# A change to a kernel

A Trainium2 kernel in raw Bass. Each change is traced through the code before it is run; then its result is given, and at the end why.

## The inputs

The reference program's inputs, by name, type and shape:

~~~text
x: float32 [1024, 512]
src: int32 [17408]
dst: int32 [17408]
edge_attr_20: float32 [17408, 20]
edge_attr_3: float32 [17408, 3]
edge_type_4: int32 [17408]
edge_weight: float32 [17408]
L0_gnn_weight: float32 [512, 512]
L0_ffn_Wq: float32 [512, 1024]
L0_ffn_bq: float32 [1024]
L0_ffn_keys: float32 [8, 2, 256, 64]
L0_ffn_w_down: float32 [65536, 512]
L0_ffn_w_up: float32 [65536, 512]
L1_gnn_W_self: float32 [512, 512]
L1_gnn_b_self: float32 [512]
L1_gnn_W_rel: float32 [4, 512, 512]
L1_gnn_b_rel: float32 [4, 512]
L1_gnn_ln1_g: float32 [512]
L1_gnn_ln1_b: float32 [512]
L1_gnn_ln2_g: float32 [512]
L1_gnn_ln2_b: float32 [512]
L1_gnn_W_ffn1: float32 [512, 1024]
L1_gnn_b_ffn1: float32 [1024]
L1_gnn_W_ffn2: float32 [1024, 512]
L1_gnn_b_ffn2: float32 [512]
L1_ffn_gate_w: float32 [8, 512]
L1_ffn_w1: float32 [8, 512, 32]
L1_ffn_b1: float32 [8, 32]
L1_ffn_w2: float32 [8, 32, 512]
L1_ffn_b2: float32 [8, 512]
L2_gnn_W_in2f_s: float32 [128, 128]
L2_gnn_W_in2f_v: float32 [128, 128]
L2_gnn_Wf1: float32 [20, 128]
L2_gnn_bf1: float32 [128]
L2_gnn_Wf2: float32 [128, 768]
L2_gnn_bf2: float32 [768]
L2_gnn_W1_s: float32 [256, 128]
L2_gnn_W1_v: float32 [256, 128]
L2_gnn_W2_s: float32 [128, 128]
L2_gnn_W2_v: float32 [128, 128]
L2_ffn_Wr: float32 [512, 8]
L2_ffn_W1: float32 [8, 512, 32]
L2_ffn_b1: float32 [8, 32]
L2_ffn_W2: float32 [8, 32, 512]
L2_ffn_b2: float32 [8, 512]
L3_gnn_W: float32 [1024, 512]
L3_gnn_b: float32 [512]
L3_ffn_Wg: float32 [512, 16]
L3_ffn_bg: float32 [16]
L3_ffn_We: float32 [16, 512, 512]
L3_ffn_be: float32 [16, 512]
~~~

## The kernel

This version passes the check below. Parts that the changes do not touch are left out, as marked.

~~~python
from contextlib import ExitStack
import math
# ... lines 3 to 8 stand in the diff
ACT = mybir.ActivationFunctionType
AX_X = mybir.AxisListType.X
P = 128
N = 1024
D = 512
NT = N // P
DC = D // P
E = 17408
EP = E // P
CH = EP + NT
SLOTS = CH * P
RS = 32
RD = 4
S_RBF, S_U, S_W, S_LO, S_OTHER = 0, 20, 23, 24, 25
D_W, D_LO, D_OTHER, D_TYPED = 0, 1, 2, 3
RBF = 20
EPS = 1e-5
ROWS = 16
PART = 4
FREED = 2
DEEP = 16
RING = 8
GROUP = EP // NT
KNOWN = 8
LEAD = 4
class Stage:
    def __init__(self, nc, tag):
        self.nc, self.tag, self.ctx, self.sems = nc, tag, ExitStack(), []
    def __enter__(self):
        return self
    def __exit__(self, *e):
        self.ctx.close()
        if self.sems:
            self.nc.clear_and_free_semaphores(self.sems)
            self.nc.all_engine_barrier(sem_only=True)
        return False
    def sb(self, name, shape, dt=F32):
        return self.ctx.enter_context(self.nc.sbuf_tensor(f"{self.tag}_{name}", shape, dt))
    def ps(self, name, shape=(P, D)):
        return self.ctx.enter_context(self.nc.psum_tensor(f"{self.tag}_{name}", list(shape), F32))
    def sem(self, name):
        self.sems.append(self.nc.alloc_semaphore(f"{self.tag}_{name}"))
        return self.sems[-1]
class Landings:
    def __init__(self, ctx, nc):
        self.sems = [ctx.enter_context(nc.semaphore(f"landed{k}")) for k in range(ROWS)]
        self.counts = [0] * ROWS
        self.scattered = [ctx.enter_context(nc.semaphore(f"scattered{u}")) for u in range(2)]
# ... lines 57 to 61 left out
class Shared:
    def __init__(self, nc, ctx):
        def sb(name, shape, dt=F32):
            return ctx.enter_context(nc.sbuf_tensor(name, shape, dt))
# ... lines 66 to 71 left out
        self.ones = sb("ones", [P, P])
        self.before = sb("before", [P, P])
# ... lines 74 to 86 left out
def make_constants(nc, c):
    with Stage(nc, "setup") as s:
        filled, made, bounded = s.sem("filled"), s.sem("made"), s.sem("bounded")
        with nc.Block() as block:
            @block.vector
            def _(dve):
                dve.memset(c.eps[:], EPS)
                dve.memset(c.ones[:], 1.0).then_inc(filled, 1)
# ... lines 95 to 97 left out
            def _(pool):
# ... lines 99 to 103 left out
                pool.affine_select(out=c.before[:], in_=c.ones[:], compare_op=ALU.is_gt, fill=0.0,
# ... lines 105 to 110 left out
def bin_edges(nc, c, a, loose_s):
    with Stage(nc, "bin") as s:
# ... lines 113 to 135 left out
        earlier, all_of = s.ps("earlier", [P, 2 * NT]), s.ps("all_of", [P, 2 * NT])
        keys_in, fields_in, padded = s.sem("keys_in"), s.sem("fields_in"), s.sem("padded")
        chain, counted, summed = s.sem("chain"), s.sem("counted"), s.sem("summed")
        cleared, x_in, squared, rooted = s.sem("cleared"), s.sem("x_in"), s.sem("squared"), s.sem("rooted")
        with nc.Block() as block:
# ... lines 141 to 161 left out
            def _(dve):
# ... lines 163 to 174 left out
                dve.sem_inc(cleared, 1)
# ... lines 176 to 182 left out
                link(dve.tensor_tensor(square[:], r, r, ALU.mult))
# ... lines 184 to 186 left out
                dve.scalar_tensor_tensor(out=rec_d[:, :, D_TYPED].bitcast(I32), in0=typ[:], scalar=float(N),
                                         in1=keys[:, 0, :], op0=ALU.mult, op1=ALU.add)
# ... lines 189 to 202 left out
                dve.tensor_tensor(r, r, length[:].unsqueeze(2).to_broadcast([P, EP, 3]), ALU.mult)
# ... lines 204 to 212 left out
                link(dve.tensor_tensor(shift[:], ends[:], chunks[:], ALU.subtract))
                link(dve.tensor_scalar(shift[:], shift[:], float(P), -1.0, ALU.mult, ALU.add))
                link(dve.tensor_tensor(shift[:].rearrange("p k b -> p (k b)"),
                                       shift[:].rearrange("p k b -> p (k b)"), earlier[:], ALU.add))
                for k in range(2):
                    for b in range(NT):
                        last = dve.scalar_tensor_tensor(out=rank[:, k, b, :], in0=rank[:, k, b, :],
                                                        scalar=shift[:, k, b:b + 1], in1=member[:, k, b, :],
                                                        op0=ALU.add, op1=ALU.mult)
# ... lines 222 to 229 left out
                dve.scalar_tensor_tensor(out=c.slot[:], in0=slot_i[:], scalar=float(CH), in1=chunk_i[:],
                                         op0=ALU.mult, op1=ALU.add)
# ... lines 232 to 244 left out
            def _(pe):
                pe.wait_ge(counted, 1)
                pe.matmul(earlier[:], c.before[:], total[:], start=True, stop=True)
                pe.matmul(all_of[:], c.ones[:], total[:], start=True, stop=True).then_inc(summed, 1)
class Scatter:
    def __init__(self, nc, c, s, order, loose, table, words):
# ... lines 251 to 254 left out
        self.copied, self.sent = s.sem("copied"), s.sem("sent")
    def copy(self, pool, g, u, first=False):
        if not first:
            pool.wait_ge(self.c.landings.scattered[u], self.base + (g - u) * (GROUP * 8))
        pool.tensor_copy(self.at[u][:], self.c.slot[:, self.order, bass.ds(g * GROUP, GROUP)])\
            .then_inc(self.copied, 1)
        pool.tensor_copy(self.recs[u][:], self.loose[:, bass.ds(g * GROUP, GROUP), :]).then_inc(self.copied, 1)
    def send(self, pool, g, u, columns):
        pool.wait_ge(self.copied, g * 2 + 2)
        pool.sem_inc(self.sent, 1)
# ... lines 265 to 267 left out
    def finish(self, pool, done):
        for u in range(2):
            pool.wait_ge(self.c.landings.scattered[u], self.base + EP // 2 * 16)
        pool.sem_inc(done, 1)
def norm(nc, c, tag, src, dst, affine=None, turned=None, columns=None, rows=None, residual=False, scatter=None):
    columns = columns or [slice(k * P, (k + 1) * P) for k in range(DC)]
    with Stage(nc, tag) as s:
# ... lines 275 to 280 left out
        stat, moment, rooted, inverted, centred, scaled, shifted, added = (s.sem(n) for n in (
            "stat", "moment", "rooted", "inverted", "centred", "scaled", "shifted", "added"))
        turned_ok, taken, stored, gains_in = s.sem("turned"), s.sem("taken"), s.sem("stored"), s.sem("gains_in")
        final = shifted if affine else centred
        with nc.Block() as block:
            if scatter:
                @block.gpsimd
                def _(pool):
                    scatter.copy(pool, 0, 0, first=True)
                    scatter.send(pool, 0, 0, range(GROUP))
            @block.sync
            def _(sp):
                if affine:
                    for k in range(2):
                        sp.dma_start(gains[:, k, :], affine[k].partition_broadcast(P)).then_inc(gains_in, 16)
# ... lines 296 to 301 left out
            def _(dve):
# ... lines 303 to 310 left out
                for t in range(NT):
                    dve.tensor_scalar(dst[:, t, :], src[:, t, :], mv[:, t, 0:1], rdev[:, t:t + 1],
                                      ALU.subtract, ALU.mult).then_inc(centred, 1)
                if affine:
                    dve.wait_ge(gains_in, 32)
                    for t in range(NT):
                        dve.wait_ge(centred, t + 1)
                        dve.tensor_tensor(dst[:, t, :], dst[:, t, :], gains[:, 0, :], ALU.mult).then_inc(scaled, 1)
# ... lines 319 to 326 left out
            def _(act):
                act.wait_ge(moment, NT)
                act.activation(dev[:], mv[:, :, 1], ACT.Sqrt, bias=c.eps[:]).then_inc(rooted, 1)
                if turned is not None:
                    for t in range(NT):
                        act.wait_ge(turned_ok, t + 1)
                        act.copy(turned[:, :, t * P:(t + 1) * P],
# ... lines 334 to 344 left out
def node_tables(nc, c, tag, weights, biases, table, scatter=None):
    R = weights.shape[0]
    with Stage(nc, tag) as s:
# ... lines 348 to 351 left out
        w_in, product, biased = s.sem("w_in"), s.sem("product"), s.sem("biased")
        stored = [s.sem(f"stored{k}") for k in range(4)]
        scattered, reloaded = s.sem("scattered_ok"), s.sem("reloaded")
        work = [(r, t) for r in range(R) for t in range(NT)]
        with nc.Block() as block:
            if scatter:
                @block.gpsimd
                def _(pool):
                    scatter.copy(pool, 1, 1, first=True)
                    scatter.send(pool, 1, 1, range(GROUP))
                    with pool.Fori(1, NT // 2) as i:
                        for u in range(2):
                            scatter.copy(pool, i * 2 + u, u)
# ... lines 365 to 367 left out
            def _(sp):
                for r in range(R):
                    sp.dma_start(w[:, r], weights[r].rearrange("(k p) d -> p k d", p=P)).then_inc(w_in, 16)
                    if biases is not None:
                        sp.dma_start(bias[:, r, :], biases[r].partition_broadcast(P)).then_inc(w_in, 16)
                for i, (r, t) in enumerate(work):
                    sp.wait_ge(biased, i + 1)
# ... lines 375 to 383 left out
            def _(pe):
                pe.wait_ge(w_in, 16 * R * (2 if biases is not None else 1))
                for i, (r, t) in enumerate(work):
                    if i >= 4:
                        pe.wait_ge(biased, i - 3)
# ... lines 389 to 393 left out
            def _(dve):
                for i, (r, t) in enumerate(work):
# ... lines 396 to 398 left out
                    if biases is not None:
                        dve.tensor_tensor(row[i % 4][:], out[i % 4][:], bias[:, r, :], ALU.add).then_inc(biased, 1)
                    else:
                        dve.tensor_copy(row[i % 4][:], out[i % 4][:]).then_inc(biased, 1)
# ... lines 403 to 407 left out
def aggregate(nc, c, tag, order, rec, index, lo, weight, table, total, degree=None, clear=False):
    with Stage(nc, tag) as s:
# ... lines 410 to 416 left out
        placed, marked, summed, added = s.sem("placed"), s.sem("marked"), s.sem("summed"), s.sem("added")
        issued, chain = s.sem("issued"), s.sem("chain")
        flat = total[:, :, :].rearrange("p t d -> p (t d)")
        LOOPS = CH // DEEP
        with nc.Block() as block:
            @block.gpsimd
            def _(pool):
                with pool.Fori(0, LOOPS) as i:
                    for h in range(DEEP // LEAD):
                        first = i * DEEP + h * LEAD
                        pool.wait_ge(summed, first + LEAD)
                        pool.tensor_copy(at[h][:], rec[:, bass.ds(first, LEAD), index].bitcast(I32))\
                            .then_inc(placed, 1)
                        pool.wait_ge(placed, i * (DEEP // LEAD) + h + 1)
                        pool.sem_inc(issued, 1)
# ... lines 432 to 437 left out
            def _(dve):
                dve.sem_inc(summed, DEEP)
                if clear:
                    dve.memset(flat, 0.0).then_inc(added, LEAD)
                else:
                    dve.sem_inc(added, LEAD)
                def one_hot(chunk, j):
                    dve.wait_ge(summed, chunk + 1)
                    low = rec[:, bass.ds(chunk, 1), lo:lo + 1].rearrange("p a b -> p (a b)")
                    if weight is None:
                        dve.tensor_scalar(hot[j][:], c.iota[:, 0:P], low, None, ALU.is_equal).then_inc(marked, 1)
                    else:
                        w = rec[:, bass.ds(chunk, 1), weight:weight + 1].rearrange("p a b -> p (a b)")
                        dve.tensor_scalar(hot[j][:], c.iota[:, 0:P], low, w,
                                          ALU.is_equal, ALU.mult).then_inc(marked, 1)
# ... lines 453 to 473 left out
                if degree is not None:
                    dve.wait_ge(summed, DEEP + CH)
                    for t in range(NT):
                        dve.scalar_tensor_tensor(out=scratch[:], in0=c.tile_of[:, order, :], scalar=float(t),
                                                 in1=deg[:], op0=ALU.is_equal, op1=ALU.mult).then_inc(chain, 1)
# ... lines 479 to 482 left out
            def _(pe):
                with pe.Fori(0, LOOPS) as i:
                    for j in range(DEEP):
                        chunk = i * DEEP + j
                        pe.wait_ge(marked, chunk + 1)
                        pe.wait_ge(added, chunk + 1)
                        if degree is not None:
                            pe.matmul(deg[:, bass.ds(chunk, 1)], hot[j][:], c.ones[:, 0:1], start=True, stop=True)
# ... lines 491 to 493 left out
def relation_update(nc, c, a, agg, degree, mixed):
    with Stage(nc, "l1u") as s:
# ... lines 496 to 499 left out
        w_in, product, read, scaled, summed, chain = (s.sem(n) for n in (
            "w_in", "product", "read", "scaled", "summed", "chain"))
        with nc.Block() as block:
            @block.sync
            def _(sp):
                sp.dma_start(w[:], a["L1_gnn_W_self"].rearrange("(k p) d -> p k d", p=P)).then_inc(w_in, 16)
                sp.dma_start(bias[:], a["L1_gnn_b_self"].partition_broadcast(P)).then_inc(w_in, 16)
# ... lines 507 to 517 left out
            def _(dve):
# ... lines 519 to 523 left out
                for t in range(NT):
# ... lines 525 to 527 left out
                    dve.scalar_tensor_tensor(out=mixed[:, t, :], in0=agg[:, t, :], scalar=rdeg[:, t:t + 1],
                                             in1=mixed[:, t, :], op0=ALU.mult, op1=ALU.add).then_inc(scaled, 1)
                    dve.wait_ge(scaled, t + 1)
                    dve.tensor_tensor(mixed[:, t, :], mixed[:, t, :], c.XL[:, t, :], ALU.add).then_inc(summed, 1)
def relation_mlp(nc, c, a, x1, x1t, out_sum):
    HC = 2 * D // P
    with Stage(nc, "l1m") as s:
# ... lines 535 to 541 left out
        w1_in, w2_in, upped, active, downed, read, summed = (s.sem(n) for n in (
            "w1_in", "w2_in", "upped", "active", "downed", "read", "summed"))
        work = [(h, n) for h in range(HC) for n in range(2)]
        with nc.Block() as block:
            @block.sync
            def _(sp):
# ... lines 548 to 550 left out
                sp.dma_start(b2[:], a["L1_gnn_b_ffn2"].partition_broadcast(P)).then_inc(w2_in, 16)
# ... lines 552 to 585 left out
def expert_mix(nc, c, tag, gate_t, w1_d, b1_d, w2_d, b2_d):
    with Stage(nc, tag) as s:
# ... lines 588 to 594 left out
        w_in, upped, active, gated, downed, added = (s.sem(n) for n in (
            "w_in", "upped", "active", "gated", "downed", "added"))
        work = [(h, n) for h in range(2) for n in range(2)]
        with nc.Block() as block:
# ... lines 599 to 630 left out
            def _(dve):
                for i, (h, n) in enumerate(work):
                    dve.wait_ge(active, i + 1)
                    part = hid[:, h, n * D:(n + 1) * D]
                    dve.tensor_tensor(part, part, wide[i][:], ALU.mult).then_inc(gated, 1)
# ... lines 636 to 638 left out
def capacity_gates(nc, c, a, gate_t):
    NE, CAP = 8, math.ceil(1.25 * N / 8)
    with Stage(nc, "cg") as s:
# ... lines 642 to 653 left out
        logits, earlier, all_of = (s.ps(n, [P, NT * NE]) for n in ("logits", "earlier", "all_of"))
        turn = [s.ps(f"turn{k}", [NE, D]) for k in range(2)]
        w_in, scored, cut, raised, chosen, counted, gates, turned, chain = (s.sem(n) for n in (
            "w_in", "scored", "cut", "raised", "chosen", "counted", "gates", "turned", "chain"))
        kept = s.sem("kept")
        def flat(t):
            return t[:].rearrange("p t e -> p (t e)")
        def over(t):
            return t.unsqueeze(2).to_broadcast([P, NT, NE])
        with nc.Block() as block:
# ... lines 664 to 667 left out
            def _(pe):
# ... lines 669 to 676 left out
                pe.matmul(all_of[:], c.ones[:], flat(taken), start=True, stop=True).then_inc(counted, 1)
# ... lines 678 to 686 left out
            def _(dve):
# ... lines 688 to 695 left out
                dve.tensor_tensor(probs[:], scores, over(top[:]), ALU.subtract).then_inc(cut, 1)
# ... lines 697 to 699 left out
                link(dve.tensor_tensor(probs[:], probs[:], over(sums[:]), ALU.mult))
# ... lines 701 to 707 left out
                for k in range(2):
                    last = dve.tensor_tensor(pick[:, k], c.iota[:, 0:NE].unsqueeze(1).to_broadcast([P, NT, NE]),
# ... lines 710 to 715 left out
                link(dve.tensor_tensor(gate[:], taken[:], probs[:], ALU.mult))
                link(dve.tensor_tensor(gate[:], gate[:], over(sums[:]), ALU.mult))
# ... lines 718 to 723 left out
                dve.scalar_tensor_tensor(out=flat(gate), in0=flat(place), scalar=float(CAP), in1=flat(gate),
                                         op0=ALU.is_lt, op1=ALU.mult).then_inc(gates, 1)
# ... lines 726 to 728 left out
def choice_gates(nc, c, a, gate_t):
    NE, CAP = 8, 64
    with Stage(nc, "eg") as s:
# ... lines 732 to 738 left out
        w_in, scored, cut, raised, chain = (s.sem(n) for n in ("w_in", "scored", "cut", "raised", "chain"))
        with nc.Block() as block:
# ... lines 741 to 756 left out
            def _(dve):
# ... lines 758 to 764 left out
                dve.tensor_scalar(top[:], top[:], -1.0, None, ALU.mult).then_inc(cut, 1)
# ... lines 766 to 768 left out
                link(dve.tensor_scalar(probs[:], probs[:], sums[:], None, ALU.mult))
# ... lines 770 to 773 left out
                link(dve.scalar_tensor_tensor(out=gate_t[:], in0=left[:], scalar=0.0, in1=probs[:],
                                              op0=ALU.is_lt, op1=ALU.mult))
def sage_update(nc, c, a, agg, degree):
    with Stage(nc, "l3u") as s:
# ... lines 778 to 783 left out
        w_in, mean, turned, taken, product, biased, clipped, chain = (s.sem(n) for n in (
            "w_in", "mean", "turned", "taken", "product", "biased", "clipped", "chain"))
        with nc.Block() as block:
            @block.sync
            def _(sp):
                sp.dma_start(w[:], a["L3_gnn_W"].rearrange("(k p) d -> p k d", p=P)).then_inc(w_in, 16)
                sp.dma_start(bias[:], a["L3_gnn_b"].partition_broadcast(P)).then_inc(w_in, 16)
            @block.tensor
            def _(pe):
# ... lines 793 to 800 left out
                for t in range(NT):
                    pe.wait_ge(taken, t + 1)
                    if t >= 4:
                        pe.wait_ge(biased, t - 3)
# ... lines 805 to 810 left out
            def _(act):
                for t in range(NT):
                    act.wait_ge(turned, t + 1)
                    act.copy(agg_t[:, :, t * P:(t + 1) * P],
                             turn[t % 2][:, :].rearrange("p (k n) -> p k n", k=DC)).then_inc(taken, 1)
            @block.vector
            def _(dve):
# ... lines 818 to 821 left out
                for t in range(NT):
                    dve.tensor_scalar(agg[:, t, :], agg[:, t, :], rdeg[:, t:t + 1], None, ALU.mult).then_inc(mean, 1)
                dve.wait_ge(w_in, 32)
                for t in range(NT):
                    dve.wait_ge(product, t + 1)
                    dve.wait_ge(turned, t + 1)
                    dve.tensor_tensor(agg[:, t, :], out[t % 4][:], bias[:], ALU.add).then_inc(biased, 1)
                    dve.wait_ge(biased, t + 1)
                    dve.scalar_tensor_tensor(out=c.X[:, t, :], in0=agg[:, t, :], scalar=0.0, in1=c.X[:, t, :],
                                             op0=ALU.max, op1=ALU.add).then_inc(clipped, 1)
def one_expert(nc, c, a):
    NE = 16
    with Stage(nc, "l3e") as s:
# ... lines 835 to 854 left out
        (w_in, base), = c.landings.take([DC + 1])
        g_in, spread, scored, cut, raised, picked, lined, product, biased, added, chain = (s.sem(n) for n in (
            "g_in", "spread", "scored", "cut", "raised", "picked", "lined", "product", "biased", "added",
            "chain"))
        with nc.Block() as block:
            @block.sync
            def _(sp):
                sp.dma_start(wg[:], a["L3_ffn_Wg"].rearrange("(k p) d -> p k d", p=P)).then_inc(g_in, 16)
                sp.dma_start(bg[:], a["L3_ffn_bg"].partition_broadcast(P)).then_inc(g_in, 16)
# ... lines 864 to 874 left out
            def _(pe):
# ... lines 876 to 881 left out
                for t in range(NT):
                    if t >= 4:
                        pe.wait_ge(biased, t - 3)
# ... lines 885 to 893 left out
            def _(dve):
# ... lines 895 to 900 left out
                link(dve.tensor_scalar(mean[:], mean[:], 1.0 / N, None, ALU.mult))
                dve.tensor_copy(mean_w[:], mean[:].unsqueeze(2).to_broadcast([P, DC, P])).then_inc(spread, 1)
# ... lines 903 to 905 left out
                dve.tensor_scalar(low[:], top[:, 0:1], -1.0, None, ALU.mult).then_inc(cut, 1)
# ... lines 907 to 910 left out
                link(dve.tensor_scalar(which[:], which[:], float(D), None, ALU.mult))
# ... lines 912 to 917 left out
                for t in range(NT):
                    dve.wait_ge(product, t + 1)
                    dve.tensor_tensor(c.XL[:, t, :], out[t % 4][:], bias[:], ALU.add).then_inc(biased, 1)
                    dve.wait_ge(biased, t + 1)
                    dve.scalar_tensor_tensor(out=c.X[:, t, :], in0=c.XL[:, t, :], scalar=gate[:], in1=c.X[:, t, :],
                                             op0=ALU.mult, op1=ALU.add).then_inc(added, 1)
HEADS, NKEYS, TOPK = 8, 256, 8
BANKS = 4
def memory_queries(nc, c, a, q):
    with Stage(nc, "m0q") as s:
# ... lines 928 to 930 left out
        w_in, product, biased = s.sem("w_in"), s.sem("product"), s.sem("biased")
        work = [(h, n) for h in range(HEADS) for n in range(2)]
        with nc.Block() as block:
# ... lines 934 to 938 left out
            def _(pe):
                pe.wait_ge(w_in, 32)
                for i, (h, n) in enumerate(work):
                    if i >= 4:
                        pe.wait_ge(biased, i - 3)
# ... lines 944 to 948 left out
            def _(act):
                act.wait_ge(w_in, 32)
                for i, (h, n) in enumerate(work):
                    act.wait_ge(product, i + 1)
                    act.activation(q[:, h, n * D:(n + 1) * D], out[i % 4][:], ACT.Identity,
                                   bias=bias[:, h:h + 1]).then_inc(biased, 1)
def memory_lookup(nc, c, a, q):
    with Stage(nc, "m0") as s:
# ... lines 957 to 977 left out
        keys_in, queried, scored, maxed, ranked = (s.sem(n) for n in ("keys_in", "queried", "scored", "maxed", "ranked"))
        steps, indexed, issued, shifted, raised = (s.sem(n) for n in ("steps", "indexed", "issued", "shifted", "raised"))
        dotted, valued, spread, used, added = (s.sem(n) for n in ("dotted", "valued", "spread", "used", "added"))
        waited, scattered, reloaded = s.sem("waited"), s.sem("scattered_ok"), s.sem("reloaded")
# ... lines 982 to 988 left out
        def over_tiles(engine, tile, before=None):
# ... lines 990 to 994 left out
        with nc.Block() as block:
# ... lines 996 to 1002 left out
            def _(act):
                def place_queries(T, p):
                    act.wait_ge(scored, T * PAIRS + p + 1)
                    for h in (2 * p, 2 * p + 1):
                        act.copy(query[h % BANKS][:], q[:, h, bass.ds(T * P, P)]).then_inc(queried, 1)
# ... lines 1008 to 1018 left out
                def tile(T, u, more):
                    for h in range(HEADS):
                        if more and h < PAIRS:
                            place_queries(T + 1, h)
                        spread_values(T, h)
                        if more and h == PAIRS + 1:
# ... lines 1025 to 1030 left out
            def _(pe):
# ... lines 1032 to 1048 left out
                def tile(T, u, more):
                    for h in range(HEADS):
                        if more and h < PAIRS:
# ... lines 1052 to 1058 left out
            def _(pool):
                def tile(T, u, more):
                    pool.wait_ge(indexed, T + 1)
                    pool.sem_inc(issued, 1)
                    scatter.copy(pool, T, u)
                    for h in range(HEADS):
                        scatter.send(pool, T, u, range(GROUP)[3 * h:3 * h + 3])
                        for first in range(0, TOPK, FREED):
                            pool.wait_ge(used, (T * HEADS + h) * TOPK + first + FREED)
                            pool.sem_inc(issued, 1)
# ... lines 1069 to 1077 left out
            def _(dve):
                dve.sem_inc(scored, 2)
                dve.sem_inc(ranked, 2)
                dve.sem_inc(spread, ROWS)
                dve.sem_inc(used, ROWS)
                dve.sem_inc(added, 2)
                def rank(T, p):
                    heads = [(h, k) for h in (2 * p, 2 * p + 1) for k in range(2)]
                    dve.wait_ge(scored, 2 + T * PAIRS + p + 1)
                    dve.sem_inc(waited, 1)
# ... lines 1088 to 1091 left out
                    dve.sem_inc(waited, 1)
# ... lines 1093 to 1095 left out
                def choose(T, u):
# ... lines 1097 to 1104 left out
                    link(dve.tensor_tensor(pairs[:], vals[:, :, 0, :].unsqueeze(3).to_broadcast(full),
                                           vals[:, :, 1, :].unsqueeze(2).to_broadcast(full), ALU.add))
                    dve.sem_inc(waited, 1)
# ... lines 1108 to 1110 left out
                    dve.sem_inc(waited, 1)
# ... lines 1112 to 1118 left out
                    dve.tensor_tensor(score[:], score[:], norms[:].unsqueeze(2).to_broadcast([P, HEADS, TOPK]),
                                      ALU.subtract).then_inc(shifted, 1)
                    link(dve.tensor_copy(half_no[:], half_at[:]))
                    wide = [P, 2 * HEADS * TOPK, TOPK]
                    link(dve.tensor_tensor(same[:].rearrange("p a n m -> p (a n) m"),
                                           c.iota[:, 0:TOPK].unsqueeze(1).to_broadcast(wide),
                                           half_no[:].rearrange("p a n -> p (a n)").unsqueeze(2).to_broadcast(wide),
                                           ALU.is_equal))
                    for k in range(2):
                        part = same[:, k].rearrange("p (h n) m -> p h n m", h=HEADS)
                        last = dve.tensor_tensor(part, part, key_no[:, :, k, :].unsqueeze(2).to_broadcast(full), ALU.mult)
                    link(last)
                    link(dve.tensor_reduce(chosen[:], same[:], AX_X, ALU.add))
                    dve.scalar_tensor_tensor(out=memory[u][:], in0=chosen[:, 0, :], scalar=float(NKEYS),
                                             in1=chosen[:, 1, :], op0=ALU.mult, op1=ALU.add).then_inc(indexed, 1)
                    for _ in range(STEPS - 4 - done[0]):
                        dve.sem_inc(steps, 1)
                        done[0] += 1
                def softmax(T, u):
# ... lines 1138 to 1143 left out
                    link(STEPS - 1, dve.tensor_tensor(share[u][:], score[:],
                                                      norms[:].unsqueeze(2).to_broadcast([P, HEADS, TOPK]), ALU.mult))
                    dve.sem_inc(steps, 1)
                def weigh(T, u, h):
                    for part in range(PARTS):
# ... lines 1149 to 1151 left out
                        for k in range(PART):
                            dve.wait_ge(landed[first + k][0], landed[first + k][1] + (T * (HEADS // 2) + h // 2 + 1) * 16)
                            last = dve.scalar_tensor_tensor(out=rows[first + k][:, 0:D], in0=c.XL[:, bass.ds(T, 1), :]
                                                            .rearrange("p a d -> p (a d)"), scalar=1.0,
                                                            in1=rows[first + k][:, 0:D], op0=ALU.mult, op1=ALU.mult,
# ... lines 1157 to 1160 left out
                        dve.scalar_tensor_tensor(out=value[place][:], in0=inner[place][:], scalar=0.0,
                                                 in1=share[u][:, h, part * PART:(part + 1) * PART],
                                                 op0=ALU.max, op1=ALU.mult).then_inc(valued, 1)
# ... lines 1164 to 1167 left out
                def tile(T, u, more):
                    for h in range(HEADS):
                        if more and 1 <= h <= PAIRS:
                            rank(T + 1, h - 1)
                        if more and h == PAIRS + 1:
                            choose(T + 1, 1 - u)
                        weigh(T, u, h)
                        if more and h == PAIRS + 1:
# ... lines 1176 to 1180 left out
                softmax(0, 0)
                over_tiles(dve, tile)
LOG2 = math.log(2.0)
Y0 = 1.0 / math.sqrt(4.0 * math.pi)
Y1 = math.sqrt(3.0 / (4.0 * math.pi))
QUAD = 4
BODY = 16
MADE = 4
AHEAD = 3
def vector_node_rows(nc, c, a):
    with Stage(nc, "t0") as s:
        w = s.sb("w", [P, 2, P])
        row = [s.sb(f"row{k}", [P, D]) for k in range(4)]
        out = [s.ps(f"out{k}") for k in range(4)]
        w_in, product, scaled = s.sem("w_in"), s.sem("product"), s.sem("scaled")
        stored = [s.sem(f"stored{k}") for k in range(4)]
        with nc.Block() as block:
            @block.sync
            def _(sp):
                sp.dma_start(w[:, 0, :], a["L2_gnn_W_in2f_s"]).then_inc(w_in, 16)
                sp.dma_start(w[:, 1, :], a["L2_gnn_W_in2f_v"]).then_inc(w_in, 16)
                for t in range(NT):
                    sp.wait_ge(scaled, t + 1)
                    sp.dma_start(c.rows[t * P:(t + 1) * P, :], row[t % 4][:]).then_inc(stored[t % 4], 16)
                for k in range(4):
                    sp.wait_ge(stored[k], 16 * (NT // 4))
            @block.tensor
            def _(pe):
                pe.wait_ge(w_in, 32)
                for t in range(NT):
                    if t >= 4:
                        pe.wait_ge(scaled, t - 3)
                    for k in range(DC):
                        last = pe.matmul(out[t % 4][:, k * P:(k + 1) * P], c.XLT[:, k, t * P:(t + 1) * P],
                                         w[:, min(k, 1), :], start=True, stop=True)
                    last.then_inc(product, 1)
            @block.scalar
            def _(act):
                for t in range(NT):
                    act.wait_ge(product, t + 1)
                    if t >= 4:
                        act.wait_ge(stored[t % 4], 16 * (t // 4))
                    act.mul(row[t % 4][:], out[t % 4][:], 1.0 / math.sqrt(P)).then_inc(scaled, 1)
def vector_messages(nc, c, a, total):
    Q, SA, SB, VA, VB = (k * P for k in (0, 1, 2, 3, 6))
    QUADS = BODY // QUAD
    with Stage(nc, "t2") as s:
# ... lines 1228 to 1234 stand in the diff
        above = [s.sb(f"above{b}", [P, D]) for b in range(QUADS)]
        hid = [s.sb(f"hid{b}", [P, D]) for b in range(QUADS)]
# ... lines 1237 to 1243 stand in the diff
        fps = [s.ps(f"fps{j}") for j in range(2)]
# ... lines 1245 to 1255 stand in the diff
        def over_bodies(engine, body):
            with engine.Fori(0, CH // BODY - 1) as i:
                body(i, True)
            body(CH // BODY - 1, False)
        with nc.Block() as block:
            @block.sync
            def _(sp):
# ... lines 1263 to 1269 stand in the diff
                    pool.wait_ge(summed, g * QUAD + 1)
                    pool.tensor_copy(at[h][:], c.rec_s[:, bass.ds(g * QUAD, QUAD), S_OTHER].bitcast(I32))\
                        .then_inc(placed, 1)
                def gather(g, h, k):
                    pool.wait_ge(placed, g + 1)
                    pool.wait_ge(summed, g * QUAD + k + 1)
                    pool.sem_inc(issued, 1)
                    pool.indirect_dma_start(rows[h * QUAD + k][:], None, c.rows[0:N, :],
                                            bass.IndirectOffsetOnAxis(ap=at[h][:, k:k + 1], axis=0))\
# ... lines 1279 to 1289 stand in the diff
                        b = j // QUAD + 1
                        if more or b < QUADS:
                            if j % QUAD == 0:
                                indices(i * QUADS + b, b % 2)
                            gather(i * QUADS + b, b % 2, j % QUAD)
                        vectors(i, j)
                indices(0, 0)
                for k in range(QUAD):
                    gather(0, 0, k)
                over_bodies(pool, body)
            @block.scalar
            def _(act):
                def attributes(g, b):
                    act.wait_ge(turned, g + 1)
                    act.sem_inc(waited, 1)
                    act.copy(attr[b % 2][:], c.rec_s[:, bass.ds(g * QUAD, QUAD), S_RBF:S_RBF + RBF]).then_inc(attr_ok, 1)
                def attributes_turned(g):
                    act.wait_ge(turned, 2 + g + 1)
                    act.copy(attr_t[:], turn[0:RBF, :]).then_inc(attr_t_ok, 1)
                def hidden(g, b):
                    act.wait_ge(pre_ok, g + 1)
                    act.wait_ge(hid_ok, g + 1)
                    act.activation(size[b][:], pre[:], ACT.Abs, bias=bf1[:]).then_inc(sized, 1)
                    act.activation(above[b][:], pre[:], ACT.Relu, bias=bf1[:]).then_inc(aboved, 1)
                    act.wait_ge(sized, g + 1)
                    act.activation(size[b][:], size[b][:], ACT.Exp, scale=-1.0).then_inc(raised, 1)
                def logarithm(g, b):
                    act.wait_ge(raised, g + 1)
                    act.activation(size[b][:], size[b][:], ACT.Ln, bias=c.ones[:, 0:1]).then_inc(logged, 1)
                def first_product(i, j):
                    slot = j % RING
                    act.wait_ge(outer, i * BODY + j + 1)
                    act.wait_ge(landed[slot][0], rows_in(i, j))
# ... lines 1323 to 1328 stand in the diff
                    act.sem_inc(waited, 1)
                    for i in range(3):
                        last = act.mul(mess[k][:, VA + i * P:VA + (i + 1) * P], mess[k][:, Q:Q + P],
                                       c.rec_s[:, bass.ds(q, 1), S_U + i:S_U + i + 1].rearrange("p a b -> p (a b)"))
                    last.then_inc(scaled, 1)
                def body(i, more):
                    for j in range(BODY):
                        if j < BODY - 1:
                            first_product(i, j + 1)
# ... lines 1338 to 1343 stand in the diff
                            if j % AHEAD == 0:
                                attributes(g, b)
                            elif j % AHEAD == 1:
                                attributes_turned(g)
                            else:
                                hidden(g, b)
                        elif more:
                            b = j - AHEAD * QUADS
                            logarithm((i + 1) * QUADS + b, b)
                for b in range(QUADS):
                    attributes(b, b)
                    attributes_turned(b)
                    hidden(b, b)
# ... lines 1357 to 1362 stand in the diff
                def turn_attributes(g, b, first=False):
                    pe.wait_ge(attr_ok, g + 1)
                    if not first:
                        pe.wait_ge(attr_t_ok, g)
                    for j in range(QUAD):
                        last = pe.transpose(turn[0:RBF, j * P:(j + 1) * P], attr[b % 2][:, j, :], c.ident[:])
                    last.then_inc(turned, 1)
                def hidden(g):
                    pe.wait_ge(attr_t_ok, g + 1)
                    pe.wait_ge(aboved, g + 1)
                    pe.matmul(pre[:], wf1[:], attr_t[:], start=True, stop=True).then_inc(pre_ok, 1)
                def sum_up(q, j):
                    k = j % MADE
                    pe.wait_ge(marked, q + 1)
                    pe.wait_ge(added, q + 1)
                    pe.wait_ge(outer, MADE + q + 1)
                    pe.wait_ge(vectored, q + 1)
                    pe.wait_ge(scaled, q + 1)
                    pe.matmul(part[j % 2][:, 0:D], hot[k][:], mess[k][:, P:P + D], start=True, stop=True)
                    pe.matmul(part[j % 2][:, D:2 * D], hot[k][:], mess[k][:, P + D:P + 2 * D], start=True, stop=True)\
                        .then_inc(summed, 1)
# ... lines 1384 to 1392 stand in the diff
                        if more and b < QUADS and j % AHEAD == 1:
                            turn_attributes(g, b)
                        if more and b < QUADS and j % AHEAD == 2:
                            hidden(g)
                        if j < BODY - 1:
                            filter_at(i, j + 1)
                        elif more:
# ... lines 1400 to 1405 stand in the diff
                filter_at(0, 0)
                over_bodies(pe, body)
            @block.vector
# ... lines 1409 to 1415 stand in the diff
                dve.sem_inc(hid_ok, QUADS)
                def hidden(g, b):
                    dve.wait_ge(logged, g + 1)
                    dve.wait_ge(aboved, g + 2)
                    dve.scalar_tensor_tensor(out=hid[b][:], in0=above[b][:], scalar=-LOG2, in1=size[b][:],
                                             op0=ALU.add, op1=ALU.add).then_inc(hid_ok, 1)
                def one_hot(i, j):
                    q, k = i * BODY + j, j % MADE
                    dve.wait_ge(summed, RING - MADE + q + 1)
                    dve.tensor_scalar(hot[k][:], c.iota[:, 0:P],
                                      c.rec_s[:, bass.ds(q, 1), S_LO:S_LO + 1].rearrange("p a b -> p (a b)"),
                                      c.rec_s[:, bass.ds(q, 1), S_W:S_W + 1].rearrange("p a b -> p (a b)"),
                                      ALU.is_equal, ALU.mult).then_inc(marked, 1)
                def message(i, j, more):
                    q, k, slot = i * BODY + j, j % MADE, j % RING
                    node, m = rows[slot], mess[k]
                    def dot(d):
# ... lines 1433 to 1453 stand in the diff
                    dve.wait_ge(added, 2 + q)
                    there = flat[:, bass.ds(tile * (2 * D), 2 * D)]
                    dve.tensor_tensor(there, there, part[j % 2][:], ALU.add).then_inc(added, 1)
                def body(i, more):
                    for j in range(BODY):
                        message(i, j, more or j < BODY - 1)
                        if j > 0:
                            add(i, j - 1, tiles)
                        if j % KNOWN == 0:
                            tiles = tiles_of(nc, c, dve, 0, i * BODY + j)
                        if more and j > AHEAD * QUADS:
                            b = j - AHEAD * QUADS - 1
                            hidden((i + 1) * QUADS + b, b)
# ... lines 1467 to 1473 stand in the diff
                over_bodies(dve, body)
def vector_update(nc, c, a, total):
    with Stage(nc, "t3") as s:
        w1 = s.sb("w1", [P, 2, 2, P])
        w2 = s.sb("w2", [P, 2, P])
        sums_t = s.sb("sums_t", [P, 8, N])
        size = s.sb("size", [P, N])
        mid = s.sb("mid", [P, 4, N])
        turn = [s.ps(f"turn{k}") for k in range(2)]
        first = [s.ps(f"first{k}") for k in range(2)]
        second = [s.ps(f"second{k}") for k in range(2)]
        w_in, w_ok, turned, taken, one, copied, sized, clipped, raised, logged, mid_ok, two, added, chain = (
            s.sem(n) for n in ("w_in", "w_ok", "turned", "taken", "one", "copied", "sized", "clipped", "raised",
                               "logged", "mid_ok", "two", "added", "chain"))
        kinds = [(0, 1)] + [(2 + i, 5 + i) for i in range(3)]
        scales = [(Y0 / 16, Y1 / math.sqrt(3.0) / 16), (Y1 / 16, Y0 / 16)]
        work = [(o, n) for o in range(4) for n in range(2)]
        with nc.Block() as block:
            @block.sync
            def _(sp):
                sp.dma_start(w1[:, 0], a["L2_gnn_W1_s_t"]).then_inc(w_in, 16)
                sp.dma_start(w1[:, 1], a["L2_gnn_W1_v_t"]).then_inc(w_in, 16)
                sp.dma_start(w2[:, 0], a["L2_gnn_W2_s"]).then_inc(w_in, 16)
                sp.dma_start(w2[:, 1], a["L2_gnn_W2_v"]).then_inc(w_in, 16)
            @block.tensor
            def _(pe):
                for i in range(NT * 2):
                    if i >= 2:
                        pe.wait_ge(taken, i - 1)
                    for k in range(4):
                        col = (i % 2 * 4 + k) * P
                        last = pe.transpose(turn[i % 2][:, k * P:(k + 1) * P], total[:, i // 2, col:col + P], c.ident[:])
                    last.then_inc(turned, 1)
                pe.wait_ge(w_ok, 6)
                pe.wait_ge(taken, NT * 2)
                for i, (o, n) in enumerate(work):
                    if i >= 2:
                        pe.wait_ge(copied, i - 1)
                    for k in range(2):
                        last = pe.matmul(first[i % 2][:], w1[:, min(o, 1), k, :],
                                         sums_t[:, kinds[o][k], n * D:(n + 1) * D], start=k == 0, stop=k == 1)
                    last.then_inc(one, 1)
                pe.wait_ge(copied, len(work))
                pe.wait_ge(mid_ok, 1)
                for t in range(NT):
                    if t >= 2:
                        pe.wait_ge(added, 2 * (t - 1))
# ... lines 1521 to 1525 left out
            def _(act):
# ... lines 1527 to 1531 left out
                for i in range(NT * 2):
                    act.wait_ge(turned, i + 1)
                    act.copy(sums_t[:, i % 2 * 4:i % 2 * 4 + 4, i // 2 * P:(i // 2 + 1) * P],
                             turn[i % 2][:].rearrange("p (k n) -> p k n", k=4)).then_inc(taken, 1)
                for i, (o, n) in enumerate(work):
                    act.wait_ge(one, i + 1)
                    act.copy(mid[:, o, n * D:(n + 1) * D], first[i % 2][:]).then_inc(copied, 1)
                    if i == 1:
                        act.wait_ge(copied, 2)
# ... lines 1541 to 1544 left out
                act.activation(size[:], size[:], ACT.Ln, bias=c.ones[:, 0:1]).then_inc(logged, 1)
# ... lines 1546 to 1639 left out
def layouts(i, np):
# ... lines 1641 to 1661 left out
    o["L2_gnn_bf2_t"] = by_kind(i["L2_gnn_bf2"])
# ... lines 1663 to 1682 left out
~~~

## The check

Each version is built for the chip and then run in the instruction-level simulator with its race detector on. The run must end, and the outputs must be finite and agree with the reference within bounds. A version can fail by a data race, a semaphore race, a deadlock, NaN or inf, wrong values, a read of memory that it has not written, or a refusal by the build. The simulator fills memory that was never written with NaN and refuses most reads of bytes that still belong to an earlier tile.

## Change 1, to the kernel above

~~~diff
--- before.py
+++ after.py
@@ -3,6 +3,7 @@
 import concourse.bass as bass
 from concourse import mybir
 F32 = mybir.dt.float32
+BF16 = mybir.dt.bfloat16
 I32 = mybir.dt.int32
 U32 = mybir.dt.uint32
 ALU = mybir.AluOpType
@@ -1228,7 +1229,10 @@
         wf1 = s.sb("wf1", [RBF, P])
         bf1 = s.sb("bf1", [P, 1])
         wf2 = s.sb("wf2", [P, D])
-        bf2 = s.sb("bf2", [P, D])
+        bf2 = s.sb("bf2", [1, D])
+        bf2_part = s.sb("bf2_part", [1, 3, D], BF16)
+        bf2_rows = s.sb("bf2_rows", [3, D], BF16)
+        ones = s.sb("ones", [3, P], BF16)
         attr = [s.sb(f"attr{k}", [P, QUAD, RBF]) for k in range(2)]
         attr_t = s.sb("attr_t", [RBF, D])
         size = [s.sb(f"size{b}", [P, D]) for b in range(QUADS)]
@@ -1237,7 +1241,7 @@
         at = [s.sb(f"at{h}", [P, QUAD], I32) for h in range(2)]
         rows = [s.sb(f"rows{j}", [P, D]) for j in range(RING)]
         hot = [s.sb(f"hot{j}", [P, P]) for j in range(MADE)]
-        filt = [s.sb(f"filt{j}", [P, D]) for j in range(MADE)]
+        filt = [s.sb(f"filt{j}", [P, P]) for j in range(MADE)]
         along = [s.sb(f"along{j}", [P, P]) for j in range(MADE)]
         mess = [s.sb(f"mess{j}", [P, 9 * P]) for j in range(MADE)]
         turn, pre = s.ps("turn"), s.ps("pre")
@@ -1245,11 +1249,12 @@
         part = [s.ps(f"part{j}", [P, 2 * D]) for j in range(2)]
         w_in, attr_ok, turned, attr_t_ok, pre_ok, sized, logged, aboved, hid_ok = (s.sem(n) for n in (
             "w_in", "attr_ok", "turned", "attr_t_ok", "pre_ok", "sized", "logged", "aboved", "hid_ok"))
-        placed, issued, marked, filtered, biased = (s.sem(n) for n in (
-            "placed", "issued", "marked", "filtered", "biased"))
+        placed, issued, marked, filtered, copied = (s.sem(n) for n in (
+            "placed", "issued", "marked", "filtered", "copied"))
         landed = c.landings.take([CH // RING] * RING)
         dots, mixed, scaled, outer, vectored, begun, summed, added, raised, waited = (s.sem(n) for n in (
             "dots", "mixed", "scaled", "outer", "vectored", "begun", "summed", "added", "raised", "waited"))
+        split, parted = s.sem("split"), s.sem("parted")
         flat = total[:, :, :].rearrange("p t d -> p (t d)")
         def rows_in(i, j):
             return landed[j % RING][1] + (i * (BODY // RING) + j // RING + 1) * 16
@@ -1263,7 +1268,11 @@
                 sp.dma_start(wf1[:], a["L2_gnn_Wf1"]).then_inc(w_in, 16)
                 sp.dma_start(bf1[:], a["L2_gnn_bf1_t"]).then_inc(w_in, 16)
                 sp.dma_start(wf2[:], a["L2_gnn_Wf2_t"]).then_inc(w_in, 16)
-                sp.dma_start(bf2[:], a["L2_gnn_bf2_t"].partition_broadcast(P)).then_inc(w_in, 16)
+                sp.dma_start(bf2[:], a["L2_gnn_bf2_t"].partition_broadcast(1)).then_inc(w_in, 16)
+                sp.wait_ge(split, 6)
+                for k in range(3):
+                    sp.dma_start(bf2_rows[k:k + 1, :], bf2_part[:, k, :]).then_inc(parted, 16)
+                sp.wait_ge(parted, 48)
             @block.gpsimd
             def _(pool):
                 def indices(g, h):
@@ -1279,11 +1288,11 @@
                         .then_inc(landed[h * QUAD + k][0], 16)
                 def vectors(i, j):
                     k, slot = j % MADE, j % RING
-                    pool.wait_ge(biased, 2 + i * BODY + j + 1)
+                    pool.wait_ge(copied, 2 + i * BODY + j + 1)
                     pool.wait_ge(landed[slot][0], rows_in(i, j))
                     pool.tensor_tensor(mess[k][:, VB:VB + 3 * P].rearrange("p (a f) -> p a f", a=3),
                                        rows[slot][:, P:4 * P].rearrange("p (a f) -> p a f", a=3),
-                                       filt[k][:, 3 * P:4 * P].unsqueeze(1).to_broadcast([P, 3, P]),
+                                       filt[k][:].unsqueeze(1).to_broadcast([P, 3, P]),
                                        ALU.mult).then_inc(vectored, 1)
                 def body(i, more):
                     for j in range(BODY):
@@ -1323,6 +1332,10 @@
                     act.sem_inc(waited, 1)
                     act.mul(along[j % MADE][:], rows[slot][:, P:2 * P],
                             c.rec_s[:, bass.ds(i * BODY + j, 1), S_U:S_U + 1].rearrange("p a b -> p (a b)")).then_inc(begun, 1)
+                def copy_filter(q, j):
+                    act.wait_ge(filtered, q + 1)
+                    act.wait_ge(marked, q + 1)
+                    act.copy(filt[j % MADE][:], fps[j % 2][:, 3 * P:4 * P]).then_inc(copied, 1)
                 def scale(q, j):
                     k = j % MADE
                     act.wait_ge(mixed, q + 1)
@@ -1338,6 +1351,8 @@
                         elif more:
                             first_product(i + 1, 0)
                         scale(i * BODY + j, j)
+                        if more or j < BODY - 1:
+                            copy_filter(i * BODY + j + 1, j + 1)
                         if more and j < AHEAD * QUADS:
                             b = j // AHEAD
                             g = (i + 1) * QUADS + b
@@ -1357,6 +1372,7 @@
                 for b in range(QUADS):
                     logarithm(b, b)
                 first_product(0, 0)
+                copy_filter(0, 0)
                 over_bodies(act, body)
             @block.tensor
             def _(pe):
@@ -1384,9 +1400,11 @@
                 def filter_at(i, j):
                     if j % QUAD == 0:
                         pe.wait_ge(hid_ok, QUADS + i * QUADS + j // QUAD + 1)
-                    pe.wait_ge(biased, i * BODY + j + 1)
+                    pe.wait_ge(copied, i * BODY + j + 1)
+                    pe.wait_ge(outer, MADE - 2 + i * BODY + j + 1)
                     pe.matmul(fps[j % 2][:], hid[j // QUAD][:, j % QUAD * P:(j % QUAD + 1) * P], wf2[:],
-                              start=True, stop=True).then_inc(filtered, 1)
+                              start=True, stop=False)
+                    pe.matmul(fps[j % 2][:], ones[:], bf2_rows[:], start=False, stop=True).then_inc(filtered, 1)
                 def body(i, more):
                     for j in range(BODY):
                         g, b = (i + 1) * QUADS + j // AHEAD, j // AHEAD
@@ -1400,6 +1418,7 @@
                             filter_at(i + 1, 0)
                         sum_up(i * BODY + j, j)
                 pe.wait_ge(w_in, 64)
+                pe.wait_ge(parted, 48)
                 for b in range(QUADS):
                     turn_attributes(b, b, first=b == 0)
                     hidden(b)
@@ -1409,7 +1428,7 @@
             def _(dve):
                 dve.memset(flat, 0.0).then_inc(added, 2)
                 dve.sem_inc(summed, RING)
-                dve.sem_inc(biased, 2)
+                dve.sem_inc(copied, 2)
                 dve.sem_inc(outer, MADE)
                 dve.sem_inc(turned, 2)
                 dve.sem_inc(aboved, 1)
@@ -1433,21 +1452,19 @@
                         dve.scalar_tensor_tensor(out=along[k][:], in0=node[:, (d + 1) * P:(d + 2) * P],
                                                  scalar=c.rec_s[:, bass.ds(q, 1), S_U + d:S_U + d + 1].rearrange("p a b -> p (a b)"),
                                                  in1=along[k][:], op0=ALU.mult, op1=ALU.add).then_inc(dots, 1)
-                    dve.wait_ge(filtered, q + 1)
-                    dve.tensor_tensor(filt[k][:], fps[j % 2][:], bf2[:], ALU.add).then_inc(biased, 1)
                     dve.wait_ge(landed[slot][0], rows_in(i, j))
                     dve.wait_ge(begun, q + 1)
                     dot(1)
-                    dve.wait_ge(biased, 2 + q + 1)
+                    dve.wait_ge(copied, 2 + q + 1)
                     dve.tensor_tensor(m[:, Q:Q + 2 * P].rearrange("p (a f) -> p a f", a=2),
-                                      filt[k][:, 0:2 * P].rearrange("p (a f) -> p a f", a=2),
+                                      fps[j % 2][:, 0:2 * P].rearrange("p (a f) -> p a f", a=2),
                                       node[:, 0:P].unsqueeze(1).to_broadcast([P, 2, P]), ALU.mult).then_inc(mixed, 1)
                     dve.wait_ge(dots, q * 2 + 1)
                     dot(2)
                     if more:
                         one_hot(i, j + 1)
                     dve.wait_ge(dots, q * 2 + 2)
-                    dve.tensor_tensor(m[:, SB:SB + P], along[k][:], filt[k][:, 2 * P:3 * P], ALU.mult).then_inc(outer, 1)
+                    dve.tensor_tensor(m[:, SB:SB + P], along[k][:], fps[j % 2][:, 2 * P:3 * P], ALU.mult).then_inc(outer, 1)
                 def add(i, j, tiles):
                     q, tile = i * BODY + j, tiles[j % KNOWN]
                     dve.wait_ge(summed, RING + q + 1)
@@ -1467,7 +1484,14 @@
                     add(i, BODY - 1, tiles)
                     if more:
                         hidden((i + 1) * QUADS + QUADS - 1, QUADS - 1)
+                dve.memset(ones[:], 1.0).then_inc(split, 1)
                 dve.wait_ge(w_in, 64)
+                for k in range(3):
+                    dve.tensor_copy(bf2_part[:, k, :], bf2[:]).then_inc(split, 1)
+                    if k < 2:
+                        dve.wait_ge(split, 1 + 2 * k + 1)
+                        dve.tensor_tensor(bf2[:], bf2[:], bf2_part[:, k, :], ALU.subtract).then_inc(split, 1)
+                        dve.wait_ge(split, 1 + 2 * k + 2)
                 for b in range(QUADS):
                     hidden(b, b)
                 one_hot(0, 0)
~~~

### Trace

1. Hunks in order.
 - The BF16 alias is added.
 - `bf2` shrinks to [1, D]. New are `bf2_part` [1,3,D], `bf2_rows` [3,D] and `ones` [3,P], all BF16.
 - `filt` becomes [P,P] × 4.
 - `biased` gives way to `copied`; `split` and `parted` are added.
 - SP loads one bias row, waits for `split` 6, moves three rows and waits for `parted` 48.
 - Pool waits on `copied` and reads `filt[k][:]`.
 - ACT gains `copy_filter` in the prologue and body.
 - DVE loses the bias add, reads `fps` directly in two products, and gains the split code.

2. Setup counts. `w_in` gets four DMAs, 64, before DVE reads `bf2`. `split` goes: memset of `ones` 1, copy k=0 2, `dve.wait_ge(split, 1 + 2 * k + 1)` = 2, subtract 3, wait 3, copy k=1 4, wait 4, subtract 5, wait 5, copy k=2 6. Each in-place subtract follows the copy that read `bf2`, and each later copy follows the subtract. SP's wait for 6 is therefore the final value. Three parts of one fp32 number reproduce it to about 24 bits.

3. Does anything read `bf2_rows` or `ones` early? Three DMAs write partitions 0, 1 and 2 of `bf2_rows`. They share `parted`, and sharing is dangerous only for intermediate values; both waiters ask for the full 48. The DMAs are issued from SP with equal dtypes, so no cast is needed. PE passes `pe.wait_ge(parted, 48)` before any filter, and that chain runs back through `split` 6, which covers the `ones` memset. All three partitions are written.

4. Operand legality. The bias matmul has `lhsT` [3,128] and `rhs` [3,512], both BF16 at partition 0, with 512 fp32 output columns in one bank. The first matmul has start=True, and the Trainium skill's PSUM page says a following matmul without it adds where the bits are set. The first writes all columns and partitions of the bank, so every bit is set. Nothing else writes `fps[j%2]` between them. The DVE products take one PSUM input and one SBUF input each, with fp32 SBUF outputs. ACT may read PSUM. Pool touches only `filt`, in SBUF. No PSUM tensor is added: turn, pre, two `fps` and two double-bank `part` still make eight banks. SBUF loses 6144 bytes of `filt` and gains about 4.3 KiB, so it does not grow.

5. Can PE overwrite `fps` while a reader remains? For filter q, `copied >= q+1` with an initial 2 means copies 0..q-2 are complete. `outer >= MADE-2+q+1 = q+3` with an initial 4 means messages 0..q-2 are complete. At q=0: copied 1 and outer 3, met by the seeds. At q=1: 2 and 4, also met. At q=2: copied 3 (copy 0) and outer 5 (message 0). At q=17: copied 18 and outer 20, so message 15. The last user of the same bank is q-2. The `mixed` product also reads the bank but precedes `outer` on DVE, whose queue is strict FIFO; the final reader is the `outer` instruction itself. The overwrite is held.

6. Do ACT and DVE read one bank together? The ACT copy is of `fps[:, 3P:4P]`, and reads against reads also collide. DVE waits `copied >= 2+q+1`, which is copy q finished, before `mixed`. At that moment ACT may only approach copy q+1, in the other bank. PE writes the other bank as well, after its own two waits. DVE's ordering after matmul q comes through ACT's `filtered >= q+1`, and that increment sits on the second matmul.

7. Is `filt[k]` rewritten before Pool has read q-4? Nothing in `copy_filter` names `vectored`. It waits `marked >= q+1`. `one_hot(q)` waits `summed >= RING-MADE+q+1 = q+5`; with the seed 8, that is sum_up q-4 done, q-3 of them. That sum_up waited `vectored >= q-4+1`. For q=4, summed must be 9, so sum_up 0, so Pool's vectors(0). The chain is sound.

8. Deadlock in the steady state. ACT at trip q runs first_product(q+1), scale(q), copy_filter(q+1). Scale(q) needs `mixed` q, which needs copy q, issued a trip earlier. Copy q+1 needs filter q+1 and one_hot(q+1). PE issues filter q+1 before sum_up(q), and it needs message q-1. One_hot(q+1) sits in message q after `mixed`, and needs sum_up(q-3). Sum_up(q) needs scale(q), which precedes the copy. No edge returns to its own start.

9. Side work on ACT now comes after the copy. At j%3=1, PE runs turn_attributes before filter q+1 and needs `attr_ok` from ACT's previous trip. At j%3=2, PE's hidden needs `attr_t_ok`, also from the previous trip. At j=15 with more, filter (i+1,0) needs `hid_ok` 4i+9, which is hidden b=0. DVE does that at j=13, after logarithm b=0 at ACT's trip 12. That logarithm follows copy 13, which needs one_hot(13) from message 12. DVE's last hidden follows add(15), whose sum_up(15) depends on scale(15) and filter 16, and the latter needs only message 14. These all move.

10. First and last trips. Prologue `copy_filter(0, 0)` needs filter 0 and `marked` 1 from `one_hot(0, 0)`, which comes after the prologue hiddens; those need only ACT work placed before the copy. Last body: ACT skips the copy at j=15 and PE skips the filter, so both stop at CH-1. Pool and DVE need copied 2+CH, which is exactly the seed plus CH copies.

11. Removed wait and `copied` owners. DVE dropped `filtered`; its `hid` overwrite at j=13 targets `hid[0]`, read by filters 0..3, long complete through `copied`. `hid[3]` is rewritten after add(15), with filter 15 proved by copy 15. The seed `dve.sem_inc(copied, 2)` precedes `marked` 1, and copy 0 waits for that, so ACT's increments cannot pass the seed. Every printed t2 use of `biased` has been replaced.

12. Weighing. No fault is found. The riskiest new access is the ACT write of `filt[k]` against Pool's read four chunks back, closed by `act.wait_ge(marked, q + 1)` through summed and vectored. Next is the direct DVE read of `fps`, closed by `pe.wait_ge(outer, MADE - 2 + i * BODY + j + 1)`. Some risk remains in how the builder takes fp32 and BF16 matmuls in one group, on which the Trainium skill does not say more. The forecast is a pass.

Verdict before the run: it passes the check (chance of passing: 86 in 100).

### Result

The version passed the check.

## Why change 1 passed

A near version failed with a data race:

~~~text
PsumBankConflict: PSUM bank conflict (core 0): Activation READ(t2_fps0) and the earlier DVE READ(t2_fps0) both use PSUM bank 2, partitions 0-31, and nothing orders them: the earlier instruction is DVE instruction #2208 and engine Activation is only synchronized with DVE instructions through #2206.
Prior Instruction I-11882 : DVE TensorTensor wait:S[t2_filtered]>=R[DVE_tmp_11869] out=[dt.float32@t2_mess0_set:[[1152, 128], [1, 256]]] in=[dt.float32@t2_fps0_set:[[512, 128], [1, 256]], dt.float32@t2_rows0_set:[[512, 128], [0, 2], [1, 128]]] op=AluOpType.mult  update:S[t2_mixed]++1
[cut]
~~~

From that version to this one:

~~~diff
--- before.py
+++ after.py
@@ -1456,5 +1456,5 @@
                     dve.wait_ge(begun, q + 1)
                     dot(1)
-                    dve.wait_ge(filtered, q + 1)
+                    dve.wait_ge(copied, 2 + q + 1)
                     dve.tensor_tensor(m[:, Q:Q + 2 * P].rearrange("p (a f) -> p a f", a=2),
                                       fps[j % 2][:, 0:2 * P].rearrange("p (a f) -> p a f", a=2),
~~~

The easiest place to break is the PSUM bank that ACT and DVE now both read. `copy_filter` reads `fps[j % 2][:, 3 * P:4 * P]` on ACT, and the `mixed` product reads columns 0 to 2P of the same bank on DVE. The columns differ, but the PSUM page makes the hazard one of bank and quadrant, reads against reads included.

`dve.wait_ge(copied, 2 + q + 1)` closes it: with the seed of 2, the value q+3 means that ACT's copy q has finished before DVE's first read of that bank. ACT's next read of it, copy q+2, is ordered too: it waits for `filtered` q+3, and PE issues that filter only after `outer` shows message q done.

The near version waited `dve.wait_ge(filtered, q + 1)` there. That orders DVE after the matmul only, and ACT's copy waits for the same matmul, so both engines may read together. The message names that pair: the DVE TensorTensor, `wait:S[t2_filtered]`, updating `t2_mixed`, and an Activation READ of `t2_fps0`, bank 2, partitions 0-31. The Activation is `copy_filter`, the only ACT read of `fps` in this stage, whose lines are all printed or in the diff.

The trace in hindsight. The forecast was right. Step 6 decided it: it names reads against reads in one bank and closes them with copied q+3, the very line in which the near version differs. Step 5 supplies the other half, the `outer` wait, recounted: q+3 less the seed of 4 leaves messages 0 to q-2 done. Step 12 ranks the `filt` rewrite as riskiest and the direct `fps` read next, closing the latter by the `outer` line; for the near version's pair the closing line is the `copied` wait of step 6. Step 4 holds on the printed lines: nothing else writes `fps`, and every PSUM tensor of the stage is printed, 1 + 1 + 2 + 4 = 8 banks. The doubt about fp32 and BF16 matmuls in one group is settled for the build and simulator; on a chip it is not run.

To carry over. When a second engine starts to read a PSUM bank directly, check that each pair of readers that share a quadrant is ordered by something that shows the other reader complete, such as a wait on it, directly or through another engine's wait; a shared wait on the producing matmul leaves reads of disjoint columns free to collide.
